# A change to a kernel

A Trainium2 kernel in raw Bass. Each change is traced through the code before it is run; then its result is given, and at the end why.

## The inputs

From the reference program:

~~~python
kernel_name = 'mk_flamingo_gated_d4_seqx_r8_c74a87'
~~~

The reference program's inputs, by name, type and shape:

~~~text
x: float32 [16, 128, 256]
ctx_2048: float32 [16, 128, 256]
mask_BxS2_bk0: bool [16, 128]
g_xattn: float32 [4]
g_ffn: float32 [4]
L0_xattn_decay: float32 []
L0_xattn_W_in: float32 [256, 256]
L0_xattn_b_in: float32 [256]
L0_xattn_W_out: float32 [256, 256]
L0_xattn_b_out: float32 [256]
L0_xattn_gamma: float32 [256]
L0_xattn_beta: float32 [256]
L0_ffn_weight: float32 [256, 256]
L0_ffn_scale_weight: float32 [256]
L0_ffn_bias: float32 [256]
L1_ffn_router_w: float32 [16, 256]
L1_ffn_w_gate: float32 [16, 256, 176]
L1_ffn_w_up: float32 [16, 256, 176]
L1_ffn_w_down: float32 [16, 176, 256]
L1_ffn_sh_gate: float32 [256, 704]
L1_ffn_sh_up: float32 [256, 704]
L1_ffn_sh_down: float32 [704, 256]
L1_ffn_sh_gate_w: float32 [256, 1]
L2_xattn_Wq: float32 [256, 256]
L2_xattn_Wk: float32 [256, 256]
L2_xattn_Wv: float32 [256, 256]
L2_ffn_wa: float32 [256, 16]
L2_ffn_rg: float32 [16, 256, 128]
L2_ffn_rgb: float32 [16, 128]
L2_ffn_rw1: float32 [16, 256, 128]
L2_ffn_rb1: float32 [16, 128]
L2_ffn_rw2: float32 [16, 128, 256]
L2_ffn_rb2: float32 [16, 256]
L2_ffn_sg: float32 [2, 256, 128]
L2_ffn_sgb: float32 [2, 128]
L2_ffn_sw1: float32 [2, 256, 128]
L2_ffn_sb1: float32 [2, 128]
L2_ffn_sw2: float32 [2, 128, 256]
L2_ffn_sb2: float32 [2, 256]
L3_xattn_gamma: float32 []
L3_ffn_gate_weight: float32 [16, 256]
L3_ffn_expert_bias: float32 [16]
L3_ffn_gate_proj: float32 [16, 128, 256]
L3_ffn_up_proj: float32 [16, 128, 256]
L3_ffn_down_proj: float32 [16, 256, 128]
L3_ffn_shared_gate: float32 [128, 256]
L3_ffn_shared_up: float32 [128, 256]
L3_ffn_shared_down: float32 [256, 128]
~~~

## The kernel

This version passes the check below. Parts that the changes do not touch are left out, as marked.

~~~python
from contextlib import ExitStack
import concourse.bass as bass
from concourse import mybir
F32 = mybir.dt.float32
BF16 = mybir.dt.bfloat16
I32 = mybir.dt.int32
U8 = mybir.dt.uint8
ALU = mybir.AluOpType
ACT = mybir.ActivationFunctionType
AX = mybir.AxisListType
ds = bass.ds
P = 128
NB = 16
D = 256
C = D // P
# ... lines 16 to 28 left out
class Chain:
    def __init__(self, eng, sem, base=0):
        self.eng, self.sem, self.base, self.n = eng, sem, base, 0
    def __call__(self, ins):
        ins.then_inc(self.sem, 1)
        self.n += 1
        self.eng.wait_ge(self.sem, self.base + self.n)
        return ins
def flat(ap):
    return ap.rearrange("p a b -> p (a b)")
class At:
    def __init__(self, k, j=None, steps=NB // 2 - 1):
        self.k, self.j, self.steps = k, j, steps
        self.u = k % 2
    def count(self, each, plus=0):
        if self.j is None:
            return self.k * each + plus
        return self.j * (2 * each) + (self.k * each + plus)
    def of(self, view):
        view = view[:]
        if self.j is None:
            return view[:, self.k:self.k + 1]
        lo = self.k - self.k % 2
        dims = "abcd"[:len(view.shape) - 2]
        pairs = view[:, lo:lo + 2 * self.steps].rearrange(f"p (j u) {' '.join(dims)} -> p j u {' '.join(dims)}", u=2)
        return pairs[:, ds(self.j, 1), self.k % 2]
# ... lines 55 to 62 left out
def each_batch(eng, body):
    body(None, At(0), At(1))
    with eng.Fori(0, NB // 2 - 1) as j:
        body(At(0, j), At(1, j), At(2, j))
        body(At(1, j), At(2, j), At(3, j))
    body(At(NB - 2), At(NB - 1), None)
def each_batch_far(eng, body):
    steps = NB // 2 - 2
# ... lines 71 to 80 left out
def _build(nc, io, top):
    def sb(name, shape, dt=F32, at=None):
        return (at or top).enter_context(nc.sbuf_tensor(name, shape, dt))
    WEIGHTS = 20 * (C * 2 * 176 + 2 * D)
    bank = [top.enter_context(nc.psum_tensor(f"bank{i}", [P, 512], F32)) for i in range(8)]
    x = sb("x", [P, NB, D])
    xn = sb("xn", [P, NB, D])
    ctx = sb("ctx", [P, NB, D])
    ctxT = sb("ctxT", [P, NB, C, P])
    weights = sb("weights", [P, WEIGHTS])
    ident = sb("ident", [P, P])
    ones = sb("ones", [P, P])
    neg_half = sb("neg_half", [P, 64])
    stats = sb("stats", [P, NB, 6])
    var = sb("var", [P, 2, NB])
    nmean = sb("nmean", [P, NB])
    rstd = sb("rstd", [P, NB])
    comb = sb("comb", [P, NB, 20])
    xs = sb("xs", [P, 2, D])
    xT = sb("xT", [P, 2, C, P])
    pack = sb("pack", [P, sum(n for _, n in PACKED)])
    small, at = {"mask": sb("mask", [P, NB, P], U8), "l2_b2": sb("l2_b2", [18, D])}, 0
    for k, n in PACKED:
        view = pack[:, at:at + n]
        small[k] = view.rearrange("p (c n) -> p c n", c=C) if k in CHUNKED else view
# ... lines 106 to 116 left out
    tg_x = sb("tg_x", [P, 4])
    tg_f = sb("tg_f", [P, 4])
    NCH, CH = 6, 18 * 256 // 6
    x_loaded, ctx_loaded, ctxT_loaded, pack_loaded, rest_loaded = (
        top.enter_context(nc.semaphore(n)) for n in ("x_loaded", "ctx_loaded", "ctxT_loaded", "pack_loaded",
# ... lines 122 to 133 left out
        gu, dn, _ = moe_views(layer)
# ... lines 135 to 139 left out
        space, at, limit = (pack, [begin], end) if layer == 1 else (weights, [18 * (C * 2 * 128 + D)], WEIGHTS)
        def carve(shape):
            n = 1
            for k in shape[1:]:
                n *= k
            view = space[0:shape[0], at[0]:at[0] + n]
            at[0] += n
            assert at[0] <= limit
            if len(shape) > 2:
                names = "abcd"[:len(shape) - 1]
                view = view.rearrange(f"p ({' '.join(names)}) -> p {' '.join(names)}",
                                      **{k: v for k, v in zip(names, shape[1:])})
            return view
# ... lines 153 to 202 left out
    def norm_tile(out, src, t):
        return nc.vector.tensor_scalar(out, t.of(src).rearrange("p a d -> p (a d)"),
                                       t.of(nmean[:]), t.of(rstd[:]), ALU.add, ALU.mult)
# ... lines 206 to 209 left out
                sem(n) for n in ("own", "pe", "e", "summed", "cw", "sumT", "inT"))
            fin = [[sem(f"{n}{i}") for n in ("fin", "var", "rstd")] for i in range(2)]
# ... lines 212 to 315 left out
                sem(n) for n in ("normed", "turned", "xT", "y", "own", "added", "w", "fin", "var", "rstd"))
# ... lines 317 to 324 left out
                def turn(t):
                    pe.wait_ge(normed, t.count(1, 1))
                    for c in range(C):
                        last = nc.tensor.transpose(bank[t.u][:, c * P:(c + 1) * P], xs[:, t.u, c * P:(c + 1) * P],
                                                   ident[:])
                    last.then_inc(turned, 1)
# ... lines 331 to 347 left out
                def body(prev, t, nxt, far):
                    act.wait_ge(turned, t.count(1, 1))
                    nc.scalar.copy(flat(xT[:, t.u]), bank[t.u][:, 0:D]).then_inc(xT_ready, 1)
# ... lines 351 to 373 left out
    def masked_attention():
        with ExitStack() as st:
            sem = lambda n: st.enter_context(nc.semaphore(f"l1a_{n}"))
            (normed, turned, xT_ready, s_ready, shift_ready, exp_ready, e_turned, eT_ready, y_ready, own,
             added, *fin) = (sem(n) for n in ("normed", "turned", "xT", "s", "shift", "exp", "et", "eT", "y", "own",
                                              "added", "fin", "var", "rstd"))
# ... lines 380 to 382 left out
            total = sb("total", [P, 2], F32, st)
# ... lines 384 to 386 left out
            eT = sb("eT", [P, 2, P], F32, st)
# ... lines 388 to 391 left out
            def _(sp):
                rows = slots_in.rearrange("(t p) d -> p t d", p=P)
# ... lines 394 to 400 left out
            def _(pe):
                pe.wait_ge(ctxT_loaded, 16)
                def scores(b):
                    pe.wait_ge(normed, b.count(1, 1))
                    for c in range(C):
                        last = nc.tensor.transpose(bank[b.u][:, c * P:(c + 1) * P], xs[:, b.u, c * P:(c + 1) * P],
                                                   ident[:])
                    last.then_inc(turned, 1)
                    pe.wait_ge(xT_ready, b.count(1, 1))
                    for c in range(C):
                        last = nc.tensor.matmul(bank[2 + b.u][:, 0:P], xT[:, b.u, c, :], flat(b.of(ctxT)[:, :, c, :]),
                                                start=(c == 0), stop=(c == C - 1))
                    last.then_inc(s_ready, 1)
                def body(prev, b, nxt, far):
                    if prev is None:
                        scores(b)
                    if nxt:
                        scores(nxt)
                    pe.wait_ge(exp_ready, b.count(1, 1))
                    nc.tensor.transpose(bank[4 + b.u][:, 0:P], e[:, b.u, :], ident[:]).then_inc(e_turned, 1)
                    pe.wait_ge(eT_ready, b.count(1, 1))
                    nc.tensor.matmul(bank[6 + b.u][:, 0:D], eT[:, b.u, :], flat(b.of(ctx)), start=True,
                                     stop=True).then_inc(y_ready, 1)
                each_batch_far(pe, body)
            @block.scalar
            def _(act):
                def copy(b):
                    act.wait_ge(turned, b.count(1, 1))
                    nc.scalar.copy(flat(xT[:, b.u]), bank[b.u][:, 0:D]).then_inc(xT_ready, 1)
                def body(prev, b, nxt, far):
                    if prev is None:
                        copy(b)
                    if nxt:
                        copy(nxt)
                    act.wait_ge(shift_ready, b.count(1, 1))
                    nc.scalar.activation(e[:, b.u, :], score[:, b.u, :], ACT.Exp, bias=shift[:, b.u:b.u + 1],
                                         accum_out=total[:, b.u:b.u + 1]).then_inc(exp_ready, 1)
                each_batch_far(act, body)
            @block.vector
            def _(dve):
# ... lines 441 to 445 left out
                def masked(b, base):
                    step = Chain(dve, own, base)
                    mk = flat(b.of(mask))
# ... lines 449 to 456 left out
                def body(prev, b, nxt, far):
# ... lines 458 to 468 left out
                    at = 10 if nxt else 6
# ... lines 470 to 480 left out
    def many_heads():
        H, HD, W = 32, 8, 8 * 9
        carve = carver()
        with ExitStack() as st:
            sem = lambda n: st.enter_context(nc.semaphore(f"l2a_{n}"))
# ... lines 486 to 488 left out
                sem(n) for n in ("normed", "cs", "turned", "xT", "p", "sq", "sum", "pow", "v", "qk", "qkt", "k",
                                 "q", "s", "e", "pv", "pvT", "back", "o", "added", "own", "mk", "fin", "var", "rstd"))
# ... lines 491 to 498 left out
            rowmask = carve([P, 4])
            v = [carve([P, H * (W + HD + 1)]) for _ in range(2)]
            e = carve([P, 2, 4, P])
            inv = carve([P, H])
            o = carve([P, H, HD])
            block = st.enter_context(nc.Block())
            PROJ, Q_T, S, PV = (bank[1], bank[5]), bank[2], bank[3:5], bank[6:8]
# ... lines 506 to 510 left out
            def _(pool):
                nc.gpsimd.memset(rowmask[:], 1.0).then_inc(mask_ready, 1)
                for i in range(2):
                    nc.gpsimd.memset(v[i][:], 0.0).then_inc(mask_ready, 1)
                pool.wait_ge(mask_ready, 3)
                for i in range(2):
                    nc.gpsimd.memset(own_columns[i][:, :, HD], 1.0).then_inc(mask_ready, 1)
                pool.wait_ge(mask_ready, 5)
                for g in range(4):
                    rm = rowmask[32 * g:32 * g + 32]
                    nc.gpsimd.affine_select(out=rm, in_=rm, compare_op=ALU.is_ge, fill=0.0, base=0,
                                            pattern=[[-HD, 4]], channel_multiplier=1).then_inc(mask_ready, 1)
                pool.wait_ge(mask_ready, 9)
                for g in range(4):
                    rm = rowmask[32 * g:32 * g + 32]
                    nc.gpsimd.affine_select(out=rm, in_=rm, compare_op=ALU.is_ge, fill=0.0, base=HD - 1,
                                            pattern=[[HD, 4]], channel_multiplier=-1).then_inc(mask_ready, 1)
                pool.wait_ge(mask_ready, 13)
                finish_pool(pool, *fin[1:])
                def roots(b, free):
                    if free is not None:
                        pool.wait_ge(qk_turned, free)
                    nc.gpsimd.tensor_copy(cT[:, b.u].rearrange("p c m -> p (c m)"),
                                          b.of(ctxT).rearrange("p a c m -> p (a c m)")).then_inc(c_staged, 1)
                    pool.wait_ge(sum_ready, b.count(1, 1))
                    nc.gpsimd.tensor_tensor(rn[:], ss[:], neg_half[:], ALU.pow).then_inc(pow_done, 1)
                def body(prev, b, nxt, far):
                    if prev is None:
                        roots(b, None)
                        roots(nxt, None)
                    if far:
                        roots(far, b.count(1, 1))
                each_batch_far(pool, body)
            @block.tensor
            def _(pe):
                def turn(b):
                    pe.wait_ge(normed, b.count(1, 1))
                    for c in range(C):
                        last = nc.tensor.transpose(bank[0][:, c * P:(c + 1) * P], xs[:, b.u, c * P:(c + 1) * P],
                                                   ident[:])
                    last.then_inc(turned, 1)
                def product(out, lhs, w):
                    for c in range(C):
                        last = nc.tensor.matmul(out, lhs[:, c, :], small[w][:, c, :], start=(c == 0),
# ... lines 555 to 561 left out
                def turn_qk(b):
                    product(bank[0][:, D:2 * D], cT[:, b.u], "l2_wv")
                    pe.wait_ge(qk_ready, b.count(1, 1))
                    for i, out in enumerate((Q_T, bank[0])):
                        for c in range(C):
                            last = nc.tensor.transpose(out[:, c * P:(c + 1) * P], qk[:, i, c * P:(c + 1) * P], ident[:])
                    last.then_inc(qk_turned, 1)
                def turn_back(b):
                    pe.wait_ge(pvT_ready, b.count(1, 1))
                    for t in range(4):
                        last = nc.tensor.transpose(PV[b.u][:, t * W:(t + 1) * W], pvT[0:W, t * P:(t + 1) * P],
                                                   ident[0:W, 0:W])
                    last.then_inc(turned_back, 1)
                def body(prev, b, nxt, far):
# ... lines 576 to 581 left out
                    for n in range(8 + 1):
                        if n < 8:
                            c, g = divmod(n, 4)
                            rows = slice(32 * g, 32 * g + 32)
                            if n == 0:
                                pe.wait_ge(q_spread, b.count(2, 2))
                                pe.wait_ge(k_ready, b.count(1, 1))
                            nc.tensor.matmul(S[n % 2][:], kT[rows, b.u, c, :],
                                             qm[b.u][rows, c].rearrange("p j q -> p (j q)"), start=True, stop=True,
                                             tile_position=(32 * g, 0)).then_inc(s_ready, 1)
                        if n >= 1:
                            m = n - 1
                            pe.wait_ge(e_ready, b.count(8, m + 1))
                            if m == 0:
                                pe.wait_ge(v_ready, b.count(1, 1))
                            for j in range(4):
                                t, i = divmod(4 * m + j, 8)
                                at = t * 8 * (W + HD + 1) + i * W
                                last = nc.tensor.matmul(PV[b.u][0:W, t * P:(t + 1) * P], v[b.u][:, at:at + W],
                                                        e[:, m % 2, j, :], start=(i == 0), stop=(i == 7))
                            last.then_inc(pv_done, 1)
                        if n == 1 and far:
                            turn(far)
                        if n == 2 and far:
                            project(far)
                        if n == 2 and prev:
                            turn_back(prev)
                        if n == 5 and nxt:
                            turn_qk(nxt)
                    if nxt is None:
                        turn_back(b)
                each_batch_far(pe, body)
            @block.scalar
            def _(act):
                def copy_x(b):
                    act.wait_ge(turned, b.count(1, 1))
                    nc.scalar.copy(flat(xT[:, 0]), bank[0][:, 0:D]).then_inc(xT_ready, 1)
# ... lines 619 to 621 left out
                def copy_v_k(b):
                    act.wait_ge(qk_turned, b.count(1, 1))
                    nc.scalar.copy(own_columns[b.u][:, :, 0:HD],
                                   bank[0][:, D:2 * D].rearrange("p (h d) -> p h d", h=H)).then_inc(v_ready, 1)
                    nc.scalar.copy(flat(kT[:, b.u]), bank[0][:, 0:D]).then_inc(k_ready, 1)
                def copy_sums(b):
                    act.wait_ge(pv_done, b.count(8, 8))
                    nc.scalar.copy(pvT[0:W, :], PV[b.u][0:W, :]).then_inc(pvT_ready, 1)
                act.wait_ge(mask_ready, 5)
                def body(prev, b, nxt, far):
                    if prev is None:
# ... lines 633 to 638 left out
                    for n in range(8):
                        act.wait_ge(s_ready, b.count(8, n + 1))
                        nc.scalar.activation(e[:, n % 2].rearrange("p j q -> p (j q)"), S[n % 2][:], ACT.Exp,
                                             scale=HD ** -0.5).then_inc(e_ready, 1)
# ... lines 643 to 650 left out
                    if nxt is None:
                        copy_sums(b)
                each_batch_far(act, body)
            @block.vector
            def _(dve):
                finish_vector(dve, *fin)
                dve.wait_ge(mask_ready, 13)
                def norm(b):
                    norm_tile(xs[:, b.u, :], x, b).then_inc(normed, 1)
                def sums(b):
                    dve.wait_ge(squared, b.count(1, 1))
                    nc.vector.tensor_reduce(ss[:], sq.rearrange("p (h d) -> p h d", d=HD), AX.X,
                                            ALU.add).then_inc(own, 1)
                    dve.wait_ge(own, b.count(1, 1))
                    nc.vector.tensor_scalar(ss[:], ss[:], 1.0 / HD, 1e-6, ALU.mult, ALU.add).then_inc(sum_ready, 1)
                def scale(b):
                    dve.wait_ge(pow_done, b.count(1, 1))
                    nc.vector.tensor_tensor(qk.rearrange("p i (h d) -> p (i h) d", h=H),
                                            PROJ[b.u][:].rearrange("p (h d) -> p h d", d=HD),
                                            rn[:].unsqueeze(2).broadcast_to([P, 2 * H, HD]),
                                            ALU.mult).then_inc(qk_ready, 1)
                def spread(b):
                    dve.wait_ge(qk_turned, b.count(1, 1))
                    for c in range(C):
                        nc.vector.tensor_tensor(qm[b.u][:, c],
                                                Q_T[:, c * P:(c + 1) * P].unsqueeze(1).broadcast_to([P, 4, P]),
                                                rowmask[:].unsqueeze(2).broadcast_to([P, 4, P]),
                                                ALU.mult).then_inc(q_spread, 1)
                def finish(b):
                    dve.wait_ge(turned_back, b.count(1, 1))
                    pv = PV[b.u][:, 0:H * (HD + 1)].rearrange("p (h d) -> p h d", h=H)
                    nc.vector.reciprocal(inv[:], pv[:, :, HD]).then_inc(o_ready, 1)
                    dve.wait_ge(o_ready, b.count(2, 1))
                    nc.vector.tensor_tensor(o[:], pv[:, :, 0:HD], inv[:].unsqueeze(2).broadcast_to([P, H, HD]),
                                            ALU.mult).then_inc(o_ready, 1)
                    dve.wait_ge(o_ready, b.count(2, 2))
                    nc.vector.scalar_tensor_tensor(flat(b.of(x)), flat(o[:]), tg_x[:, 2:3], flat(b.of(x)), ALU.mult,
                                                   ALU.add).then_inc(added, 1)
                    dve.wait_ge(added, b.count(1, 1))
                    nc.vector.bn_stats(flat(b.of(stats)), flat(b.of(x)))
                def body(prev, b, nxt, far):
                    if prev is None:
                        norm(b)
                        norm(nxt)
                        sums(b)
                        scale(b)
                        sums(nxt)
                        spread(b)
                    if far:
                        dve.wait_ge(turned, b.count(1, 1))
                        norm(far)
                    if nxt:
                        scale(nxt)
                    if prev:
                        finish(prev)
                    if far:
                        sums(far)
                    if nxt:
                        spread(nxt)
                    if nxt is None:
                        finish(b)
# ... lines 712 to 896 stand in the diff
        router = small[f"l{layer}_router"]
        with ExitStack() as st:
            sem = lambda n: nc.alloc_semaphore(f"r{layer}_{n}")
            turned, xT_ready, l_ready, own, act_done, to_act, taken = (
                sem(n) for n in ("turned", "xT", "l", "own", "act", "ta", "taken"))
            carve = carver(layer)
            lg = carve([P, NB, R])
            prob = carve([P, NB, PAD])
            rep = carve([P, NB, PAD])
            row = carve([P, 3, NB])
            sel = carve([P, NB, NE])
            acc = carve([P, NE, NB])
            go_on = carve([P, NE, NB])
            nt = carve([P, 2, NE])
            before = carve([P, P])
            normed, xn_ready, *fin = (sem(n) for n in ("normed", "xn", "fin", "var", "rstd"))
            sel_ready, counted, tri_ready = (sem(n) for n in ("sel", "counted", "tri"))
            block = st.enter_context(nc.Block())
            @block.gpsimd
            def _(pool):
                nc.gpsimd.memset(before[:], 1.0).then_inc(tri_ready, 1)
                pool.wait_ge(tri_ready, 1)
                nc.gpsimd.affine_select(out=before[:], in_=before[:], compare_op=ALU.is_gt, fill=0.0, base=0,
                                        pattern=[[1, P]], channel_multiplier=-1).then_inc(tri_ready, 1)
                pool.wait_ge(tri_ready, 2)
                finish_pool(pool, *fin[1:])
            @block.tensor
            def _(pe):
                def turn(b):
                    pe.wait_ge(normed, b.count(1, 1))
                    for c in range(C):
                        last = nc.tensor.transpose(bank[b.u][:, c * P:(c + 1) * P], xs[:, b.u, c * P:(c + 1) * P],
                                                   ident[:])
                    last.then_inc(turned, 1)
                def body(prev, b, nxt, far):
                    if prev is None:
                        turn(b)
                    if nxt:
                        turn(nxt)
                    pe.wait_ge(xT_ready, b.count(1, 1))
                    pe.wait_ge(taken, b.count(1, 1))
                    for c in range(C):
                        last = nc.tensor.matmul(bank[2 + b.u][:, 0:R], xT[:, b.u, c, :], router[:, c, :],
                                                start=(c == 0), stop=(c == C - 1))
                    last.then_inc(l_ready, 1)
                each_batch_far(pe, body)
                pe.wait_ge(tri_ready, 2)
                pe.wait_ge(sel_ready, 1)
                nc.tensor.matmul(bank[2][:, 0:D], before[:], flat(sel[:]), start=True, stop=True)
                nc.tensor.matmul(bank[3][:, 0:D], ones[:], sel[:].rearrange("p t e -> p e t"), start=True,
                                 stop=True).then_inc(counted, 1)
            @block.scalar
            def _(act):
                def body(prev, b, nxt, far):
                    act.wait_ge(turned, b.count(1, 1))
                    nc.scalar.copy(flat(xT[:, b.u]), bank[b.u][:, 0:D]).then_inc(xT_ready, 1)
                each_batch_far(act, body)
                act.wait_ge(to_act, 1)
                if layer == 1:
                    nc.scalar.activation(prob[:, :, 0:NE], prob[:, :, 0:NE], ACT.Exp).then_inc(act_done, 1)
# ... lines 957 to 960 left out
            def _(dve):
                bc = lambda a, n=NE: a.unsqueeze(2).broadcast_to([P, NB, n])
                nc.vector.memset(prob[:], FILL).then_inc(own, 1)
                nc.vector.memset(best[:], FILL).then_inc(own, 1)
                finish_vector(dve, *fin)
                dve.sem_inc(taken, 2)
                def body(prev, b, nxt, far):
                    if prev is None:
                        norm_tile(xs[:, 0, :], x, b).then_inc(normed, 1)
                        norm_tile(xs[:, 1, :], x, nxt).then_inc(normed, 1)
                    if far:
                        dve.wait_ge(turned, b.count(1, 1))
                        norm_tile(xs[:, far.u, :], x, far).then_inc(normed, 1)
                    norm_tile(flat(b.of(xn)), x, b).then_inc(xn_ready, 1)
                    dve.wait_ge(l_ready, b.count(1, 1))
                    nc.vector.tensor_copy(flat(b.of(lg)), bank[2 + b.u][:, 0:R]).then_inc(taken, 1)
# ... lines 977 to 979 left out
                dve.wait_ge(own, 2)
                step = Chain(dve, own, 2)
                if layer == 1:
                    step(nc.vector.tensor_reduce(row[:, 0, :], lg[:, :, 0:NE], AX.X, ALU.max))
# ... lines 984 to 986 left out
                    step(nc.vector.tensor_reduce(row[:, 0, :], prob[:, :, 0:NE], AX.X, ALU.add))
                    step(nc.vector.reciprocal(row[:, 0, :], row[:, 0, :]))
                    step(nc.vector.tensor_tensor(prob[:, :, 0:NE], prob[:, :, 0:NE], bc(row[:, 0, :]), ALU.mult))
                    score = prob[:, :, 0:NE]
                else:
# ... lines 992 to 996 left out
                    else:
                        g4 = prob[:, :, 0:NE].rearrange("p t (g i) -> p t g i", g=4)
                        step(nc.vector.tensor_tensor(prob[:, :, 0:NE], score,
                                                     small["l3_ebias"][:].unsqueeze(1).broadcast_to([P, NB, NE]),
# ... lines 1001 to 1030 left out
                for i in range(NB):
                    nc.vector.max(best[:, i, :], prob[:, i, 0:NE]).then_inc(own, 1)
                step.n += NB
                dve.wait_ge(own, 2 + step.n)
                step(nc.vector.memset(best[:, :, m["k"]:8], FILL))
                for i in range(NB):
                    nc.vector.match_replace(rep[:, i, :], best[:, i, :], prob[:, i, :], TAKEN).then_inc(own, 1)
                step.n += NB
                dve.wait_ge(own, 2 + step.n)
# ... lines 1040 to 1108 left out
        step = Chain(pool, own)
# ... lines 1110 to 1120 left out
    def slot_experts(layer):
        m = MOE[layer]
        I, parts = m["I"], m["parts"]
        k, shared, first, routed = shape_of(layer)
        total = first + routed
        gu_w, dn_w, kp = moe_views(layer)
        func = ACT.Gelu if layer == 2 else ACT.Silu
        U = 4 if layer == 1 else 8
        turns = total // U - 1
        with ExitStack() as st:
            sem = lambda n: nc.alloc_semaphore(f"m{layer}_{n}")
# ... lines 1132 to 1146 left out
            GU, HT, Y, XT = bank[0:2], bank[2:4], bank[4:6], bank[6:8]
# ... lines 1148 to 1150 left out
            class Tile:
# ... lines 1152 to 1155 left out
                def there(self):
                    return self.j is not None or 0 <= self.c < total
                def count(self, plus=1):
                    return self.c + plus if self.j is None else self.j * U + (self.c + plus)
                def count_dma(self, plus=1):
                    turn = (self.c // U + plus) * 16
                    return turn if self.j is None else self.j * 16 + turn
                def of(self, view):
                    if self.j is None:
                        return view[:, self.c:self.c + 1]
                    lo = self.c - self.c % U
                    names = " ".join("abcd"[:len(view.shape) - 2])
                    v = view[:, lo:lo + U * turns].rearrange(f"p (j u) {names} -> p j u {names}", u=U)
                    return v[:, ds(self.j, 1), self.c % U]
# ... lines 1170 to 1188 left out
            def _(sp):
# ... lines 1190 to 1196 left out
                rows = slots_in[0:routed * P].rearrange("(j u p) d -> p j u d", p=P, u=U)
# ... lines 1198 to 1202 left out
            def _(pe):
# ... lines 1204 to 1211 left out
                def turn_x(n):
                    pe.wait_ge(loaded[n.c % U], n.count_dma())
                    for c in range(C):
                        last = nc.tensor.transpose(XT[n.c % 2][:, c * P:(c + 1) * P],
                                                   flat(xg[n.c % U])[:, c * P:(c + 1) * P], ident[:])
                    last.then_inc(turned, 1)
                def gate_up(n, e):
                    out = GU[n.c % 2][:, 0:2 * I]
                    pe.wait_ge(xT_ready, n.count())
                    for c in range(C):
                        last = nc.tensor.matmul(out, xT[:, n.c % 2, c, :], flat(gu_w[:, ds(e, 1), c, :]),
# ... lines 1223 to 1271 left out
                def step(n):
                    for part, n in ((copy_x, n), (gate, n - 1), (copy_h, n - 2), (store_y, n - 4)):
                        if n.there():
                            part(n)
# ... lines 1276 to 1290 left out
                def step(n):
                    for part, n in ((hidden, n - 1), (copy_y, n - 3)):
                        if n.there():
                            part(n)
# ... lines 1295 to 1305 left out
            own = sem("own")
# ... lines 1307 to 1315 left out
                    def turn(t):
                        nc.tensor.transpose(CT[t % 2][0:E, 0:P], comb[:, t, 0:E], ident[:]).then_inc(c_turned, 1)
# ... lines 1318 to 1332 left out
            added = sem("added")
# ... lines 1334 to 1404 left out
def kernel(**inputs):
# ... lines 1406 to 1458 left out
    io["slots_in"] = nc.dram_tensor("slots_in", [ROUTED * P, D], F32, kind="Internal").ap()
    io["slots_out"] = nc.dram_tensor("slots_out", [TILES * P, D], F32, kind="Internal").ap()
# ... lines 1461 to 1463 left out
~~~

## The check

Each version is built for the chip and then run in the instruction-level simulator with its race detector on. The run must end, and the outputs must be finite and agree with the reference within bounds. A version can fail by a data race, a semaphore race, a deadlock, NaN or inf, wrong values, a read of memory that it has not written, or a refusal by the build. The simulator fills memory that was never written with NaN and refuses most reads of bytes that still belong to an earlier tile.

## Change 1, to the kernel above

~~~diff
--- before.py
+++ after.py
@@ -712,185 +712,242 @@
                 each_batch_far(dve, body)
     def channel_heads():
         H, HD, L = 8, 16, D
-        scale = HD ** -0.5
-        G, N = 4, 8
+        G, N, AHEAD, SB, TB = 4, 8, 14, 3, 3
         carve = carver()
         with ExitStack() as st:
             sem = lambda n: st.enter_context(nc.semaphore(f"l3a_{n}"))
-            (normed, k_spread, v_ready, s_ready, m_ready, e_ready, e_turned, eT_ready, pv_done, i_ready, o_ready,
-             o_turned, out_ready, added, mask_ready, *fin) = (
-                sem(n) for n in ("normed", "ks", "v", "s", "m", "e", "et", "eT", "pv", "i", "o", "ot", "out", "added",
-                                 "mk", "fin", "var", "rstd"))
+            (factors, normed, k_ready, v_ready, s_ready, m_ready, m_turned, xm_ready, st_ready, e_ready, pv_done,
+             pv_copied, o_turned, i_ready, o_ready, back, added, mask_ready, cleared, own, *fin) = (
+                sem(n) for n in ("f", "normed", "k", "v", "s", "m", "mt", "xm", "st", "e", "pv", "pvc", "ot", "i", "o",
+                                 "back", "added", "mk", "clr", "own", "fin", "var", "rstd"))
+            half = carve([P, 2])
+            minus = carve([P, 2])
+            rs = carve([P, 2, NB])
+            nm = carve([P, 2, NB])
+            xh = [carve([P, 2, L]) for _ in range(2)]
+            xm = [carve([P, 2, L]) for _ in range(2)]
             km = [carve([P, 2, L]) for _ in range(2)]
-            rowmask = carve([P, 2, L])
-            mx = carve([P, 4, 2])
-            e = [carve([P, 2, L]) for _ in range(4)]
-            eT = carve([P, 2, 4, P])
-            v = [carve([P, C, H * (P + HD)]) for _ in range(2)]
-            total = carve([P, 2, 2, H])
-            o = carve([P, 2, H, HD])
-            out = carve([P, L])
+            v = [carve([P, C, G, 2, 32]) for _ in range(2)]
+            peak = [carve([P, 2, 2 * P]) for _ in range(2)]
+            eT = carve([P, N, 2, L])
+            pv = carve([P, 2, L])
+            inv = carve([P, 2, 2 * G])
+            o = carve([P, L])
             gf = carve([P, 1])
             block = st.enter_context(nc.Block())
-            S = (bank[0], bank[1], bank[5], bank[7])
-            PV, E_T, O_T = bank[3:5], bank[2], bank[6]
+            S, ST, PV, T = bank[0:SB], bank[SB:SB + TB], bank[6], bank[7]
+            def steps():
+                for t in range(-AHEAD, N * (NB + 1) + 2):
+                    yield t, t // N, t % N
+            def there(b):
+                return 0 <= b < NB
             @block.sync
             def _(sp):
                 load_experts(sp, 3)
             @block.gpsimd
             def _(pool):
-                nc.gpsimd.memset(rowmask[:], -scale).then_inc(mask_ready, 1)
+                nc.gpsimd.memset(half[:], 1.0).then_inc(mask_ready, 1)
+                nc.gpsimd.memset(minus[:], 0.0).then_inc(mask_ready, 1)
                 for i in range(2):
-                    nc.gpsimd.memset(v[i][:], 0.0).then_inc(mask_ready, 1)
-                pool.wait_ge(mask_ready, 3)
+                    nc.gpsimd.memset(v[i][:], 1.0).then_inc(mask_ready, 1)
+                pool.wait_ge(mask_ready, 4)
                 for g in range(G):
-                    rm = rowmask[32 * g:32 * g + 32]
-                    nc.gpsimd.affine_select(out=rm, in_=rm, compare_op=ALU.is_ge, fill=0.0, base=0,
-                                            pattern=[[-HD, 2], [0, L]], channel_multiplier=1).then_inc(mask_ready, 1)
-                pool.wait_ge(mask_ready, 3 + G)
+                    rows = slice(32 * g, 32 * g + 32)
+                    nc.gpsimd.affine_select(out=half[rows], in_=half[rows], compare_op=ALU.is_ge, fill=0.0, base=0,
+                                            pattern=[[-HD, 2]], channel_multiplier=1).then_inc(mask_ready, 1)
+                    nc.gpsimd.affine_select(out=minus[rows], in_=minus[rows], compare_op=ALU.not_equal, fill=-1.0,
+                                            base=-HD, pattern=[[HD, 2]], channel_multiplier=1).then_inc(mask_ready, 1)
+                pool.wait_ge(mask_ready, 4 + 2 * G)
                 for g in range(G):
-                    rm = rowmask[32 * g:32 * g + 32]
-                    nc.gpsimd.affine_select(out=rm, in_=rm, compare_op=ALU.is_ge, fill=0.0, base=HD - 1,
-                                            pattern=[[HD, 2], [0, L]], channel_multiplier=-1).then_inc(mask_ready, 1)
-                pool.wait_ge(mask_ready, 3 + 2 * G)
+                    rows = slice(32 * g, 32 * g + 32)
+                    nc.gpsimd.affine_select(out=half[rows], in_=half[rows], compare_op=ALU.is_ge, fill=0.0,
+                                            base=HD - 1, pattern=[[HD, 2]], channel_multiplier=-1
+                                            ).then_inc(mask_ready, 1)
+                pool.wait_ge(mask_ready, 4 + 3 * G)
                 finish_pool(pool, *fin[1:])
-                def prep(b, free):
-                    if free is not None:
-                        pool.wait_ge(pv_done, free)
+                def keys(b):
                     for j in range(2):
-                        nc.gpsimd.tensor_tensor(km[b.u][:, j, :], flat(b.of(ctx)), rowmask[:, j, :],
-                                                ALU.mult).then_inc(k_spread, 1)
-                    for c in range(C):
-                        nc.gpsimd.tensor_copy(v[b.u][:, c, :].rearrange("p (h w) -> p h w", h=H)[:, :, 0:HD],
-                                              flat(b.of(ctxT)[:, :, c, :]).rearrange("p (h d) -> p h d", h=H)
+                        nc.gpsimd.tensor_scalar(km[b % 2][:, j, :], ctx[:, b, :], half[:, j:j + 1], minus[:, j:j + 1],
+                                                ALU.mult, ALU.add).then_inc(k_ready, 1)
+                def queries_side(b):
+                    for j in range(2):
+                        nc.gpsimd.tensor_copy(v[b % 2][:, :, :, j, HD * j:HD * j + HD],
+                                              ctxT[:, b].rearrange("p c (g j d) -> p c g j d", g=G, j=2)[:, :, :, j, :]
                                               ).then_inc(v_ready, 1)
-                def body(prev, b, nxt):
-                    if prev is None:
-                        prep(b, None)
-                    if nxt:
-                        prep(nxt, prev and prev.count(N, N))
-                each_batch(pool, body)
+                for b in range(NB):
+                    if b >= 2:
+                        pool.wait_ge(st_ready, N * (b - 1))
+                    keys(b)
+                    if b >= 2:
+                        pool.wait_ge(pv_done, C * (b - 1))
+                    queries_side(b)
             @block.tensor
             def _(pe):
-                def scores(b, n):
-                    qh, g = divmod(n, G)
-                    rows = slice(32 * g, 32 * g + 32)
-                    if n == 0:
-                        pe.wait_ge(normed, b.count(1, 1))
-                        pe.wait_ge(k_spread, b.count(2, 2))
-                        pe.wait_ge(v_ready, b.count(2, 2))
-                    nc.tensor.matmul(S[n % 4][:], xs[rows, b.u, qh * P:(qh + 1) * P],
-                                     km[b.u][rows].rearrange("p j l -> p (j l)"), start=True, stop=True,
-                                     tile_position=(32 * g, 0)).then_inc(s_ready, 1)
-                def turn(b, n):
-                    pe.wait_ge(e_ready, b.count(2 * N, 2 * n + 2))
-                    if not (b.j is None and b.k == 0 and n == 0):
-                        pe.wait_ge(eT_ready, b.count(N, n))
+                def turn_peaks(b):
+                    pe.wait_ge(m_ready, N * (b + 1))
+                    if b >= 3:
+                        pe.wait_ge(added, b - 2)
                     for j in range(2):
-                        for c in range(C):
-                            k = j * C + c
-                            last = nc.tensor.transpose(E_T[:, k * P:(k + 1) * P],
-                                                       e[n % 4][:, j, c * P:(c + 1) * P], ident[:])
-                    last.then_inc(e_turned, 1)
-                def values(b, n):
-                    qh, g = divmod(n, G)
-                    pe.wait_ge(eT_ready, b.count(N, n + 1))
+                        for qh in range(2):
+                            last = nc.tensor.transpose(T[:, j * L + qh * P:j * L + (qh + 1) * P],
+                                                       peak[b % 2][:, qh, j * P:(j + 1) * P], ident[:])
+                    last.then_inc(m_turned, 1)
+                def values(b, c):
+                    pe.wait_ge(e_ready, N * b + G * (c + 1))
+                    if c == 0:
+                        pe.wait_ge(v_ready, 2 * (b + 1))
+                        if b:
+                            pe.wait_ge(pv_copied, b)
                     for j in range(2):
-                        h = 2 * g + j
-                        for c in range(C):
-                            last = nc.tensor.matmul(PV[b.u][:, qh * P:(qh + 1) * P], v[b.u][:, c, h * P:(h + 1) * P],
-                                                    eT[:, n % 2, j * C + c, :], start=(h == 0 and c == 0),
-                                                    stop=(h == H - 1 and c == C - 1))
+                        for g in range(G):
+                            last = nc.tensor.matmul(PV[32 * g:32 * g + 32, j * L:(j + 1) * L], v[b % 2][:, c, g, j, :],
+                                                    eT[:, c * G + g, j, :], start=(c == 0 and j == 0),
+                                                    stop=(c == C - 1), skip_group_check=True,
+                                                    tile_position=(0, 32 * g))
                     last.then_inc(pv_done, 1)
+                def turn_values(b):
+                    pe.wait_ge(pv_copied, b + 1)
+                    if there(b + 2):
+                        pe.wait_ge(xm_ready, b + 3)
+                    else:
+                        pe.wait_ge(added, b)
+                    for j in range(2):
+                        for qh in range(2):
+                            last = nc.tensor.transpose(T[:, j * L + qh * P:j * L + (qh + 1) * P],
+                                                       pv[:, j, qh * P:(qh + 1) * P], ident[:])
+                    last.then_inc(o_turned, 1)
                 def turn_back(b):
-                    pe.wait_ge(o_ready, b.count(1, 1))
+                    pe.wait_ge(o_ready, 2 * (b + 1))
                     for qh in range(2):
-                        last = nc.tensor.transpose(O_T[:, qh * P:(qh + 1) * P],
-                                                   o[:, qh].rearrange("p h d -> p (h d)"), ident[:])
-                    last.then_inc(o_turned, 1)
-                def body(prev, b, nxt):
-                    for n in range(N):
-                        scores(b, n)
-                        if n >= 2:
-                            turn(b, n - 2)
-                        elif prev:
-                            turn(prev, N - 2 + n)
-                        if n >= 3:
-                            values(b, n - 3)
-                        elif prev:
-                            values(prev, N - 3 + n)
-                        if n == 5 and prev:
-                            turn_back(prev)
-                    if nxt is None:
-                        turn(b, N - 2)
-                        values(b, N - 3)
-                        turn(b, N - 1)
-                        values(b, N - 2)
-                        values(b, N - 1)
-                        turn_back(b)
-                each_batch(pe, body)
+                        last = nc.tensor.transpose(T[:, qh * P:(qh + 1) * P], o[:, qh * P:(qh + 1) * P], ident[:])
+                    last.then_inc(back, 1)
+                for t, b, n in steps():
+                    s = t + AHEAD
+                    tiles = []
+                    if s < N * NB:
+                        bs, ns = divmod(s, N)
+                        if ns == 0:
+                            pe.wait_ge(normed, 2 * (bs + 1))
+                        if s >= SB:
+                            pe.wait_ge(m_ready, s - SB + 1)
+                    if there(b):
+                        if n == 0:
+                            pe.wait_ge(xm_ready, b + 1)
+                            pe.wait_ge(k_ready, 2 * (b + 1))
+                        if t >= TB:
+                            pe.wait_ge(e_ready, t - TB + 1)
+                    for j in range(2):
+                        if s < N * NB:
+                            qh, g = divmod(ns, G)
+                            rows = slice(32 * g, 32 * g + 32)
+                            last = nc.tensor.matmul(S[s % SB][:, j * L:(j + 1) * L],
+                                                    xh[bs % 2][rows, j, qh * P:(qh + 1) * P], ctx[rows, bs, :],
+                                                    start=True, stop=True, tile_position=(32 * g, 0))
+                            if j == 1:
+                                last.then_inc(s_ready, 1)
+                        if there(b):
+                            c, g = divmod(n, G)
+                            rows = slice(32 * g, 32 * g + 32)
+                            last = nc.tensor.matmul(ST[t % TB][:, j * L:(j + 1) * L],
+                                                    km[b % 2][rows, j, c * P:(c + 1) * P], xm[b % 2][rows, j, :],
+                                                    start=True, stop=True, tile_position=(32 * g, 0))
+                            if j == 1:
+                                last.then_inc(st_ready, 1)
+                    if n == 2 and there(b - 1):
+                        values(b - 1, 1)
+                    if n == 3 and there(b + 1):
+                        turn_peaks(b + 1)
+                    if n == 5 and there(b - 1):
+                        turn_values(b - 1)
+                    if n == 6 and there(b):
+                        values(b, 0)
+                    if n == 7 and there(b - 1):
+                        turn_back(b - 1)
             @block.scalar
             def _(act):
-                def body(prev, b, nxt):
-                    for n in range(N):
-                        qh, g = divmod(n, G)
-                        act.wait_ge(m_ready, b.count(N, n + 1))
-                        for j in range(2):
-                            nc.scalar.activation(e[n % 4][:, j, :], S[n % 4][:, j * L:(j + 1) * L], ACT.Exp,
-                                                 bias=mx[:, n % 4, j:j + 1], scale=-1.0,
-                                                 accum_out=total[:, b.u, qh, 2 * g + j:2 * g + j + 1]
-                                                 ).then_inc(e_ready, 1)
-                each_batch(act, body)
+                def norm(b):
+                    for j in range(2):
+                        nc.scalar.activation(xh[b % 2][:, j, :], x[:, b, :], ACT.Identity, bias=nm[:, j, b:b + 1],
+                                             scale=rs[:, j, b:b + 1]).then_inc(normed, 1)
+                act.wait_ge(factors, 1)
+                norm(0)
+                norm(1)
+                for t, b, n in steps():
+                    if there(b):
+                        act.wait_ge(st_ready, t + 1)
+                        if b and n % G == 0:
+                            act.wait_ge(pv_done, C * (b - 1) + n // G + 1)
+                        nc.scalar.activation(eT[:, n].rearrange("p j q -> p (j q)"), ST[t % TB][:], ACT.Exp,
+                                             scale=HD ** -0.5).then_inc(e_ready, 1)
+                    if n == 3 and there(b - 1):
+                        act.wait_ge(pv_done, C * b)
+                        if b >= 2:
+                            act.wait_ge(o_turned, b - 1)
+                        nc.scalar.copy(pv[:].rearrange("p j q -> p (j q)"), PV[:]).then_inc(pv_copied, 1)
+                    if n == 6 and b + 3 >= 2 and there(b + 3):
+                        act.wait_ge(xm_ready, b + 2)
+                        norm(b + 3)
             @block.vector
             def _(dve):
-                nc.vector.tensor_tensor(gf[:], small["l3_gamma"], tg_x[:, 3:4], ALU.mult)
+                step = Chain(dve, own)
+                step(nc.vector.tensor_tensor(gf[:], small["l3_gamma"], tg_x[:, 3:4], ALU.mult))
+                for i in range(2):
+                    nc.vector.memset(peak[i][:], 0.0).then_inc(cleared, 1)
                 finish_vector(dve, *fin)
-                def extremes(b, n):
-                    dve.wait_ge(s_ready, b.count(N, n + 1))
-                    nc.vector.tensor_reduce(mx[:, n % 4, :], S[n % 4][:].rearrange("p (j l) -> p j l", j=2), AX.X,
-                                            ALU.min).then_inc(m_ready, 1)
-                def copy(b, n):
-                    dve.wait_ge(e_turned, b.count(N, n + 1))
-                    nc.vector.tensor_copy(eT[:, n % 2].rearrange("p a q -> p (a q)"),
-                                          E_T[:]).then_inc(eT_ready, 1)
+                dve.wait_ge(mask_ready, 4 + 3 * G)
+                for j in range(2):
+                    step(nc.vector.tensor_scalar(rs[:, j, :], rstd[:], half[:, j:j + 1], None, ALU.mult))
+                step(nc.vector.tensor_tensor(nm[:, 0, :], rs[:, 0, :], nmean[:], ALU.mult))
+                nc.vector.tensor_tensor(nm[:, 1, :], rs[:, 1, :], nmean[:], ALU.mult).then_inc(factors, 1)
+                dve.wait_ge(cleared, 2)
+                def peaks(s):
+                    b, n = divmod(s, N)
+                    qh, g = divmod(n, G)
+                    dve.wait_ge(s_ready, s + 1)
+                    if n == 0 and b >= 2:
+                        dve.wait_ge(m_turned, b - 1)
+                    at = HD + 32 * g
+                    step_j = P - HD
+                    nc.vector.tensor_reduce(peak[b % 2][:, qh, at:at + step_j + 1:step_j],
+                                            S[s % SB][:].rearrange("p (j l) -> p j l", j=2), AX.X,
+                                            ALU.max).then_inc(m_ready, 1)
+                def put_peaks(b):
+                    dve.wait_ge(m_turned, b + 1)
+                    if b >= 2:
+                        dve.wait_ge(st_ready, N * (b - 1))
+                    nc.vector.tensor_tensor(xm[b % 2][:].rearrange("p j q -> p (j q)"),
+                                            xh[b % 2][:].rearrange("p j q -> p (j q)"), T[:],
+                                            ALU.add).then_inc(xm_ready, 1)
                 def divide(b):
-                    dve.wait_ge(e_ready, b.count(2 * N, 2 * N))
-                    tot = flat(total[:, b.u])
-                    nc.vector.reciprocal(tot, tot).then_inc(i_ready, 1)
-                    dve.wait_ge(i_ready, b.count(1, 1))
-                    nc.vector.tensor_copy(o[:].rearrange("p q h d -> p (q h) d"),
-                                          tot.unsqueeze(2).broadcast_to([P, 2 * H, HD])).then_inc(o_ready, 1)
+                    dve.wait_ge(o_turned, b + 1)
+                    sums = T[:, HD:HD + 2 * (L - HD)].rearrange("p (j s) -> p j s", j=2)[:, :, 0:L - HD:32]
+                    nc.vector.reciprocal(inv[:], sums).then_inc(i_ready, 1)
+                    if b:
+                        dve.wait_ge(back, b)
+                    dve.wait_ge(i_ready, b + 1)
+                    for j in range(2):
+                        own_rows = slice(HD * j, HD * j + HD)
+                        nc.vector.tensor_tensor(
+                            o[:].rearrange("p (k w) -> p k w", w=32)[:, :, own_rows],
+                            T[:, j * L:(j + 1) * L].rearrange("p (k w) -> p k w", w=32)[:, :, own_rows],
+                            inv[:, j].unsqueeze(2).broadcast_to([P, 2 * G, HD]), ALU.mult).then_inc(o_ready, 1)
                 def add(b):
-                    dve.wait_ge(o_turned, b.count(1, 1))
-                    dve.wait_ge(pv_done, b.count(N, N))
-                    nc.vector.tensor_scalar(out[:], PV[b.u][:, 0:L], gf[:, 0:1], None, ALU.mult).then_inc(out_ready, 1)
-                    dve.wait_ge(out_ready, b.count(2, 1))
-                    nc.vector.tensor_tensor(out[:], out[:], O_T[:, 0:L], ALU.mult).then_inc(out_ready, 1)
-                    dve.wait_ge(out_ready, b.count(2, 2))
-                    nc.vector.tensor_tensor(flat(b.of(x)), flat(b.of(x)), out[:], ALU.add).then_inc(added, 1)
-                    dve.wait_ge(added, b.count(1, 1))
-                    nc.vector.bn_stats(flat(b.of(stats)), flat(b.of(x)))
-                def body(prev, b, nxt):
-                    if prev is None:
-                        norm_tile(xs[:, b.u, :], x, b).then_inc(normed, 1)
-                    for n in range(N):
-                        extremes(b, n)
-                        if n >= 2:
-                            copy(b, n - 2)
-                        elif prev:
-                            copy(prev, N - 2 + n)
-                        if prev and n == 3:
-                            divide(prev)
-                        if prev and n == 7:
-                            add(prev)
-                        if nxt and n == 5:
-                            norm_tile(xs[:, nxt.u, :], x, nxt).then_inc(normed, 1)
-                    if nxt is None:
-                        copy(b, N - 2)
-                        copy(b, N - 1)
-                        divide(b)
-                        add(b)
-                each_batch(dve, body)
+                    dve.wait_ge(back, b + 1)
+                    nc.vector.scalar_tensor_tensor(x[:, b, :], T[:, 0:L], gf[:, 0:1], x[:, b, :], ALU.mult,
+                                                   ALU.add).then_inc(added, 1)
+                for t, b, n in steps():
+                    s = t + AHEAD - 1
+                    if n == 0 and there(b - 2):
+                        add(b - 2)
+                    if n == 1 and there(b - 2):
+                        dve.wait_ge(added, b - 1)
+                        nc.vector.bn_stats(stats[:, b - 2, :], x[:, b - 2, :])
+                    if n == 4 and there(b + 1):
+                        put_peaks(b + 1)
+                    if n == 6 and there(b - 1):
+                        divide(b - 1)
+                    if 0 <= s < N * NB:
+                        peaks(s)
     def route(layer):
         m = MOE[layer]
         R = 17 if layer == 1 else 16
~~~

### Trace

1. Hunks, in order.
   - Constants: `scale` goes; AHEAD=14, SB=TB=3 arrive.
   - Semaphores: 20 names plus `fin`.
   - Carved buffers: half, minus, rs, nm, xh, xm, km, v, peak, eT, pv, inv, o, gf.
   - Banks: S=0..2, ST=3..5, PV=6, T=7.
   - Pool: masks, keys, `queries_side`.
   - PE: scores two batches ahead, transposed scores, values, three kinds of transpose into T.
   - ACT: norm, exp, copy of PV.
   - DVE: factors, peaks, put_peaks, divide, add, bn_stats.
   - All loops are unrolled over t from -14 to 137.

2. Names and space. The tuple has 20 names before `*fin` and the string list has 20 before "fin", "var", "rstd". Floats per partition: half, minus, rs, nm 68; xh, xm, km, v, peak 1024 each, 5120; eT 4096; pv 512; inv 16; o 256; gf 1. The sum is 10069. The layer≠1 carver has 24320-13824=10496, so the `assert` holds with 427 floats (1708 bytes) to spare.

3. Masks. `half` keeps p-16j>=0 and then 15+16j-p>=0, so it is 1 on partitions 16j..16j+15 of each quadrant. `minus` is -1 where p-16+16j==0: row 16 for j=0, row 0 for j=1. The counts are 1+1+2=4, then 8 (4+2G=12), then 4 (4+3G=16). They match each wait, and each pass over the same bytes waits on the previous one.

4. Does the peak reach the row that has -1? `at`=16+32g with step 112 gives column 16+32g for j=0 and 128+32g for j=1, which is 32g in j's block. The largest column is 112+112=224, below 256. After `turn_peaks` these are T rows 16+32g and 32g, exactly the `minus` rows. xh is zero there because rs and nm carry `half`. So ST = s - max, in [l, q] orientation, and exp uses HD**-0.5. The other peak columns are zero from the memset, closed by `dve.wait_ge(cleared, 2)`.

5. Values. v is 1.0 except columns 16j..16j+15, which hold ctxT, so the other half's rows of PV hold the exp sum. `sums` starts at 16; its j stride is 240, so j=1 starts at 256; 0:240:32 gives 8 entries, the shape of `inv` [P,2,8]. T columns 16+32k and 256+32k are the sum rows for j=0 and j=1. `o` then receives its own 16 rows of every 32, both halves covering all 256 columns.

6. Could `start=(c == 0 and j == 0)` lose a sum? For each g the j=0 matmul clears the bits of bank 6 in quadrant g only: the Trainium skill's PSUM page says a zero region is the bank times the written quadrants, and M=32. The j=1, c=0 matmul finds clear bits and overwrites; c=1 adds to both halves. All j=0 starts precede j=1, and no other writer uses bank 6. The four outputs are different column tiles over the same rows, on disjoint partitions.

7. S and ST banks. S[s%3] waits `m_ready` s-2, so peaks(s-3) is done; ST[t%3] waits `e_ready` t-2, so exp(t-3) is done. Different row tiles therefore never meet in one bank without a wait, and the two j writes use one row tile. The interleaved S and ST matmuls use different banks.

8. Bank T, a middle round at batch b: turn_peaks(b+1) at n=3, put_peaks(b+1), turn_values(b-1) at n=5, divide, turn_back(b-1) at n=7, add(b-1) at (b+1,0), turn_peaks(b+2). The waits are `xm_ready` (b-1)+3=b+2; `o_ready` 2b; `added` (b+2)-2=b. Each covers the last reader. In the first rounds turn_peaks(1) and (2) have no `added` wait, but no values were turned yet, and PE waited `xm_ready` b+1 at n=0. In the last rounds turn_values(14) and (15) wait `added` 14 and 15, made by add(13) and add(14) at DVE (15,0) and (16,0).

9. SBUF reuse.
   - xh: norm(b+3) waits `xm_ready` b+2, so put_peaks(b+1), and through `m_ready` all scores of that parity, are over.
   - xm: put_peaks(b) waits `st_ready` 8(b-1). km waits the same.
   - v: waits `pv_done` 2(b-1).
   - eT: ACT waits 2(b-1)+n//4+1, so values(b-1, n//4) is done.
   - pv: waits `o_turned` b-1.
   - peak: waits `m_turned` b-1.
   - o: waits `back` b.
   - inv: could reciprocal overwrite it while the previous multiply reads? `o_turned` b+1 follows PE's turn_back(b-1), which waited `o_ready` 2b. That orders it.

10. First reads. norm(0) and norm(1) follow `factors`; nm[0] is waited by Chain and nm[1] increments `factors`. norm(2) is at (-1,6), after put_peaks(0) at (-1,4), and is needed at s=16, t=2. `b + 3 >= 2` yields batches 2 to 15 once each.

11. Deadlock? DVE step t needs PE only to t-1: peaks(t+13) is a score of PE step t-1; put_peaks at n=4 needs turn_peaks at n=3; divide at 6 needs 5; add at (b,0) needs (b-1,7). PE step t needs DVE at t-1 or earlier: at (b,3) turn_peaks needs peaks 8b+15, done at DVE step 8b+2. PE needs ACT only before t; ACT (b,3) needs ST of (b,3), issued before turn_peaks, and values(b-1,1) at (b,2). values(b,0) at n=6 needs the copy at n=3. Pool at batch b needs only batch b-2 consumed. The last step, 137, is (17,1): add(15) is at 136 and its bn_stats at 137.

12. Operand rules. Each DVE instruction has at most one PSUM tensor input (xh+T, T*inv, T with x); Pool touches only SBUF. ACT Identity takes [P,1] scale and bias, which the Trainium skill's ScalarE page allows. Tile positions agree with start partitions 32g. `finish_vector` and `finish_pool` bodies are left out; their calls keep their arguments and order after the masks.

13. bn_stats reads x after `added` b-1, the count for batch b-2. add writes x[:, b] after its norm read, ordered through `normed`, the scores and the PE chain.

14. No fault was found. The riskiest new access is the sharing of bank T by three transposes per batch, closed by `pe.wait_ge(xm_ready, b + 3)`, `pe.wait_ge(o_ready, 2 * (b + 1))` and `pe.wait_ge(added, b - 2)`. The remaining doubt is the builder's acceptance of the column-tiled group and the unrolled length. The forecast is a pass.

Verdict before the run: it passes the check (chance of passing: 84 in 100).

### Result

The version passed the check. It also gave the right result on a Trainium2 chip.

## Why change 1 passed

A near version failed with a data race:

~~~text
PsumBankConflict: PSUM bank conflict (core 0): PE WRITE(bank7) and the earlier DVE READ(bank7) both use PSUM bank 7, partitions 0-31, and nothing orders them: the earlier instruction is DVE instruction #1810 and engine PE is only synchronized with DVE instructions through #1809.
[cut]
~~~

From that version to this one:

~~~diff
--- before.py
+++ after.py
@@ -810,4 +810,6 @@
                     if there(b + 2):
                         pe.wait_ge(xm_ready, b + 3)
+                    else:
+                        pe.wait_ge(added, b)
                     for j in range(2):
                         for qh in range(2):
~~~

Bank 7 (`T`) is rewritten three times per batch and read by `put_peaks`, `divide` and `add`, so each PE rewrite needs a wait covering its last DVE reader. The weak place is the tail. `turn_values(b)` normally waits `xm_ready` b+3, that is `put_peaks(b+2)`, which follows `add(b-1)` on the DVE queue. For b = 14 and 15 there is no `put_peaks(b+2)`, so `pe.wait_ge(added, b)` takes over: 14 and 15 are reached only by `add(13)` and `add(14)`.

The near version lacks that `else`. At PE step (15,5) the latest DVE instruction that its waits cover is the second multiply of `divide(13)`, through `o_ready` 28 in `turn_back(13)`; the `xm_ready` 16 wait at (15,0) covers only the earlier `put_peaks(15)`. The scores ended at s = 127, so no later `m_ready` wait helps. The next DVE instruction is `add(13)`, which reads `T`. This fits the message: PE synchronized through #1809 (likely that multiply), unordered with #1810 (likely `add(13)`). b = 15 has the same gap; not run.

The rule is the PSUM page's: two engines must not touch one bank and quadrant at once. The message applies it to a pair that nothing orders. The chip run is for this version; the near one is not shown on a chip.

The trace in hindsight. Step 8 decided it: it ran the last rounds, where turn_values(14) and (15) "wait `added` 14 and 15, made by add(13) and add(14)", exactly the near version's gap. Step 14's list of closing lines leaves that wait out.

Two false statements, both harmless. Step 1: "All loops are unrolled over t from -14 to 137"; Pool runs `for b in range(NB)`. Step 12: "order after the masks"; true of `finish_pool`, but `finish_vector(dve, *fin)` stands before `dve.wait_ge(mask_ready, 4 + 3 * G)`.

Recounted and right: 10069 of 10496 floats, mask counts 4, 12 and 16, last step 137. Step 2 rests on the left-out default of `carver()`, step 12 on the left-out finish bodies. The result settles step 14's doubts about the column-tiled group and the unrolled length.

To carry over. When a software-pipelined loop reuses one PSUM bank for several purposes and a wait relies on a later batch's work, run the final batches, where that work no longer exists, and find which wait then orders the bank's last reader before the next write.
